# A change to a kernel

A Trainium2 kernel in Tile for eight cores. Each change is traced through the code before it is run; then its result is given, and at the end why.

## The inputs

From the reference program:

~~~python
kernel_name = 'mk_xattn_ffn_d1_seqx_r2_aa3513'
~~~

The reference program's inputs, by name, type and shape, before any split over the cores:

~~~text
x: bfloat16 [8, 512, 512]
ctx_1024: bfloat16 [8, 77, 512]
L0_xattn_Wq: bfloat16 [512, 512]
L0_xattn_bq: bfloat16 [512]
L0_xattn_Wk: bfloat16 [512, 512]
L0_xattn_bk: bfloat16 [512]
L0_xattn_Wv: bfloat16 [512, 512]
L0_xattn_bv: bfloat16 [512]
L0_xattn_Wo: bfloat16 [512, 512]
L0_xattn_bo: bfloat16 [512]
L0_ffn_ln1_weight: bfloat16 [512]
L0_ffn_ln1_bias: bfloat16 [512]
L0_ffn_ln2_weight: bfloat16 [512]
L0_ffn_ln2_bias: bfloat16 [512]
L0_ffn_qkv_weight: bfloat16 [768, 512]
L0_ffn_proj_weight: bfloat16 [512, 512]
L0_ffn_router_weight: bfloat16 [512, 8]
L0_ffn_moe_w1: bfloat16 [8, 512, 1024]
L0_ffn_moe_w2: bfloat16 [8, 1024, 512]
~~~

## The kernel

This version passes the check below.

~~~python
import concourse.bass as bass
from concourse import mybir
from concourse.masks import make_identity
AF = mybir.ActivationFunctionType
OP = mybir.AluOpType
F32 = mybir.dt.float32
BF = mybir.dt.bfloat16
I32 = mybir.dt.int32
U32 = mybir.dt.uint32
ET = mybir.EngineType
AX = mybir.AxisListType
GROUP = [list(range(8))]
EPS = 1e-5
CAP = 1280.0
NEG = -1.0e30
SCALE = 1.0 / (32.0 ** 0.5)
HALF = 256
def input_shard_spec():
    return {}
def kernel(tc, ins, outs):
    nc = tc.nc
    out = outs[0]
    V, S, G, PE = nc.vector, nc.scalar, nc.gpsimd, nc.tensor
    x_rows = ins["x"].rearrange("s (q r) d -> (s q) r d", r=32)
    ctx_rows = ins["ctx_1024"].rearrange("s k d -> (s k) d")
    pid = nc.partition_id()
    with (
        tc.sbuf_pool(name="const", bufs=1) as cp,
        tc.sbuf_pool(name="wts", bufs=1) as wp,
        tc.sbuf_pool(name="keep", bufs=1) as kp,
        tc.psum_pool(name="ps", bufs=1) as pp,
    ):
        nbank = [0]
        def bank(dtype=F32, n=512, i=None):
            if i is None:
                nbank[0] = (nbank[0] + 1) % 8
                i = nbank[0]
            return pp.tile([128, n], dtype, name=f"b{i}")
        ident = cp.tile([128, 128], BF, name="ident")
        make_identity(nc, ident[:])
        ones = cp.tile([128, 128], BF, name="ones")
        V.memset(ones[:], 1.0)
        tri = cp.tile([128, 128], BF, name="tri")
        V.memset(tri[:], 1.0)
        mhalf = cp.tile([128, 4], F32, name="mhalf")
        V.memset(mhalf[:], -0.5)
        mall = cp.tile([77, 8, 3, 4], BF, name="mall")
        V.memset(mall[:], 1.0)
        fall = cp.tile([128, 8, 8], F32, name="fall")
        V.memset(fall[:], 1.0)
        rows = kp.tile([24, 128], BF, name="rows")
        xt = kp.tile([128, 4, 512], BF, name="xt")
        resid = kp.tile([128, 4, 512], F32, name="resid")
        z = kp.tile([128, 4, 512], BF, name="z")
        vecs = kp.tile([128, 24], F32, name="vecs")
        rw = kp.tile([128, 4, 8], BF, name="rw")
        lg = kp.tile([128, 4, 8], F32, name="lg")
        def warm(n, i):
            b = bank(i=i)
            for _ in range(n):
                PE.matmul(b[:], ident[:], ones[:].unsqueeze(1).to_broadcast([128, 4, 128]), start=True, stop=True)
        with tc.sbuf_pool(name="A", bufs=1) as ap_, tc.manual_schedule(engines={ET.PE, ET.DVE, ET.Activation, ET.Pool, ET.SP}):
            a1_cm = tc.sbuf_pool(name="A1", bufs=1)
            a1 = a1_cm.__enter__()
            ctx = a1.tile([77, 512], BF, name="ctx")
            wk = a1.tile([128, 4, 512], BF, name="wA")
            wv = ap_.tile([128, 4, 512], BF, name="wB")
            wq = a1.tile([128, 4, 512], BF, name="wq")
            bvb = ap_.tile([128, 512], BF, name="bvb")
            bob = ap_.tile([128, 512], BF, name="bob")
            qkvr = a1.tile([128, 6, 512], BF, name="qkvr")
            def wview(n):
                return ins[n].rearrange("(k p) d -> p k d", p=128)
            qv = ins["L0_ffn_qkv_weight"].rearrange("(g c d) h -> g d c h", g=4, c=6, d=32)
            for i, n in enumerate(["L0_xattn_bq", "L0_xattn_bk", "L0_ffn_ln1_weight", "L0_ffn_ln1_bias", "L0_ffn_ln2_weight", "L0_ffn_ln2_bias"]):
                nc.scalar.dma_start(rows[4 * i : 4 * i + 4, :], ins[n].rearrange("(m p) -> m p", p=128))
            nc.scalar.dma_start(bvb[:], ins["L0_xattn_bv"][:].partition_broadcast(128))
            nc.scalar.dma_start(bob[:], ins["L0_xattn_bo"][:].partition_broadcast(128))
            nc.scalar.dma_start(rw[:], wview("L0_ffn_router_weight"))
            nc.sync.dma_start(wk[:], wview("L0_xattn_Wk"))
            nc.sync.dma_start(ctx[:], ins["ctx_1024"][bass.ds(pid, 1), :, :].rearrange("a k d -> (a k) d"))
            nc.sync.dma_start(xt[:], x_rows[:, bass.ds(pid * 4, 4), :])
            nc.sync.dma_start(wv[:], wview("L0_xattn_Wv"))
            nc.sync.dma_start(wq[:], wview("L0_xattn_Wq"))
            for g in range(4):
                nc.sync.dma_start(qkvr[32 * g : 32 * g + 32, :, :], qv[g])
            KW = 4 * 77
            kva = a1.tile([128, 8, KW + 528], BF, name="kva")
            cc_cm = tc.collective(replica_groups=GROUP, shared_outs=[kva[:]], sems=1)
            cc = cc_cm.__enter__()
            kvm = a1.tile([128, KW + 528], BF, name="kvm")
            vm = kvm[:, KW:].rearrange("p (h d) -> p h d", h=16)
            G.memset(kvm[:, KW:], 0.0)
            G.memset(vm[0:77, :, 32:33], 1.0)
            G.affine_select(mall[:], mall[:], pattern=[[4, 8], [32, 3], [1, 4]], compare_op=OP.is_ge, fill=0.0, base=0, channel_multiplier=-1)
            maskX = cp.tile([77, 12], BF, name="maskX")
            pid_p = G.partition_id()
            G.tensor_copy(maskX[:], mall[:, bass.ds(pid_p, 1), :, :].rearrange("p a b c -> p (a b c)"))
            warm(14, 7)
            bvec = bank(BF, 1024, i=0)
            PE.transpose(bvec[:, 0:24], rows[:], ident[0:24, 0:24])
            bq, bk = vecs[:, 0:4], vecs[:, 4:8]
            l1w, l1b, l2w, l2b = vecs[:, 8:12], vecs[:, 12:16], vecs[:, 16:20], vecs[:, 20:24]
            ctxT = a1.tile([128, 4, 77], BF, name="ctxT")
            b = bank(BF, 1024, i=1)
            for k in range(4):
                PE.transpose(b[:, k * 128 : k * 128 + 77], ctx[:, k * 128 : k * 128 + 128], ident[0:77, 0:77])
            S.copy(ctxT[:], b[:, 0:512].rearrange("p (k c) -> p k c", k=4)[:, :, 0:77])
            b = bank(i=2)
            for m in range(4):
                for k in range(4):
                    PE.matmul(b[:, m * 77 : m * 77 + 77], wk[:, k, m * 128 : m * 128 + 128], ctxT[:, k, :], start=(k == 0), stop=(k == 3))
            mva = ap_.tile([128, 4, 2], F32, name="mva")
            ra = ap_.tile([128, 4], F32, name="ra")
            def xstats(t):
                st = ap_.tile([128, 6], F32, name=f"sta{t}")
                V.bn_stats(st[:], xt[:, t, :])
                V.bn_aggr(mva[:, t, :], st[:])
                if t == 3:
                    V.tensor_scalar(ra[:], mva[:, :, 1], EPS, None, op0=OP.add)
                    G.tensor_tensor(ra[:], ra[:], mhalf[:], op=OP.pow)
            def xnorm(t):
                xn = a1.tile([128, 512], BF, name=f"xn{t % 2}")
                V.tensor_scalar(xn[:], xt[:, t, :], mva[:, t, 0:1], ra[:, t : t + 1], op0=OP.subtract, op1=OP.mult)
                return xn
            for t in range(4):
                xstats(t)
            V.tensor_copy(vecs[:], bvec[:, 0:24])
            V.tensor_tensor(
                kvm[:, 0:KW].rearrange("p (m c) -> p m c", m=4), b[:, 0:KW].rearrange("p (m c) -> p m c", m=4),
                bk.unsqueeze(2).to_broadcast([128, 4, 77]), op=OP.add,
            )
            b = bank(i=3)
            for k in range(4):
                PE.matmul(b[0:77, :], ctxT[:, k, :], wv[:, k, :], start=(k == 0), stop=(k == 3))
            xn0 = xnorm(0)
            V.tensor_tensor(
                vm[0:77, :, 0:32], b[0:77, :].rearrange("p (h d) -> p h d", h=16), bvb[0:77, :].rearrange("p (h d) -> p h d", h=16), op=OP.add,
            )
            inc = cc.remote_dma_broadcast_einops(kva[:], kvm[:], remote_sem=cc.sems[0], repeat="R p f -> S p R f")
            cc.wait_inc(cc.sems[0], inc, acquire=[kva[:]])
            cc_cm.__exit__(None, None, None)
            wo = ap_.tile([128, 4, 512], BF, name="wB")
            prr = a1.tile([128, 4, 512], BF, name="wA")
            V.tensor_copy(wo[0:1, 0, 0:1], kvm[0:1, KW : KW + 1])
            w1s, w2s = {}, {}
            nc.sync.dma_start(wo[:], wview("L0_xattn_Wo"))
            nc.sync.dma_start(prr[:], wview("L0_ffn_proj_weight"))
            def fetch(e):
                a = w1s[e] = wp.tile([128, 4, 1024], BF, name=f"w1{e % 6}")
                nc.sync.dma_start(a[:], ins["L0_ffn_moe_w1"][e].rearrange("(k p) f -> p k f", p=128))
                c = w2s[e] = wp.tile([128, 8, 512], BF, name=f"w2{e % 6}")
                nc.sync.dma_start(c[:], ins["L0_ffn_moe_w2"][e].rearrange("(k p) f -> p k f", p=128))
            for e in range(6):
                fetch(e)
            xnT = a1.tile([128, 4, 128, 4], BF, name="xnT")
            for t in range(4):
                xn = xn0 if t == 0 else xnorm(t)
                b = bank(BF, 1024, i=4 + t % 2)
                for k in range(4):
                    PE.transpose(b[:, k * 128 : k * 128 + 128], xn[:, k * 128 : k * 128 + 128], ident[:])
                (V.tensor_copy if t == 1 else S.copy)(xnT[:, :, :, t], b[:, 0:512].rearrange("p (k c) -> p k c", k=4))
            QT = a1.tile([128, 4, 512], BF, name="QT")
            for m in range(4):
                b = bank(i=m)
                for k in range(4):
                    PE.matmul(b[:], wq[:, k, m * 128 : m * 128 + 128], xnT[:, k, :, :].rearrange("p c t -> p (c t)"), start=(k == 0), stop=(k == 3))
                if m % 2:
                    V.tensor_scalar(QT[:, m, :], b[:], bq[:, m : m + 1], None, op0=OP.add)
                else:
                    S.activation(QT[:, m, :], b[:], AF.Identity, bias=bq[:, m : m + 1])
            x1 = ap_.tile([128, 4, 512], F32, name="x1")
            for t in range(4):
                G.tensor_tensor(x1[:, t, :], xt[:, t, :], bob[:], op=OP.add)
            WT = ap_.tile([128, 4, 6, 128], BF, name="WT")
            WTu = a1.tile([128, 4, 6, 128], BF, name="WTu")
            l1bc = ap_.tile([128, 4], BF, name="l1bc")
            V.tensor_copy(l1bc[:], l1b)
            for k in range(4):
                b = bank(BF, 1024, i=4 + k)
                for c in range(6):
                    PE.transpose(b[:, c * 128 : c * 128 + 128], qkvr[:, c, k * 128 : k * 128 + 128], ident[:])
                S.copy(WTu[:, k, :, :].rearrange("p c d -> p (c d)"), b[:, 0:768])
                V.tensor_scalar(WT[:, k, :, :].rearrange("p c d -> p (c d)"), b[:, 0:768], l1w[:, k : k + 1], None, op0=OP.mult)
            G.affine_select(tri[:], tri[:], pattern=[[1, 128]], compare_op=OP.is_gt, fill=0.0, base=0, channel_multiplier=-1)
            iota256 = cp.tile([128, HALF], BF, name="iota256")
            G.iota(iota256[:], pattern=[[1, HALF]], base=0, channel_multiplier=0, allow_small_or_imprecise_dtypes=True)
            iotaf = cp.tile([128, HALF], F32, name="iotaf")
            G.iota(iotaf[:], pattern=[[1, HALF]], base=0, channel_multiplier=0, allow_small_or_imprecise_dtypes=True)
            iota8 = cp.tile([128, 8], F32, name="iota8")
            G.iota(iota8[:], pattern=[[1, 8]], base=0, channel_multiplier=0, allow_small_or_imprecise_dtypes=True)
            pi = cp.tile([128, 1], I32, name="pi")
            G.iota(pi[:], pattern=[[0, 1]], base=0, channel_multiplier=1)
            cs = cp.tile([128, 8, 16], F32, name="cs")
            G.iota(cs[:], pattern=[[1, 8], [0, 16]], base=0, channel_multiplier=0, allow_small_or_imprecise_dtypes=True)
            cil = cp.tile([128, 8, 16], F32, name="cil")
            G.iota(cil[:], pattern=[[0, 8], [1, 16]], base=0, channel_multiplier=0, allow_small_or_imprecise_dtypes=True)
            G.affine_select(fall[:], fall[:], pattern=[[1, 8], [-1, 8]], compare_op=OP.is_gt, fill=0.0, base=0, channel_multiplier=0)
            less = cp.tile([128, 8], F32, name="less")
            G.tensor_copy(less[:], fall[:, bass.ds(pid_p, 1), :].rearrange("p a b -> p (a b)"))
            def masks():
                pil = cp.tile([128, 1], I32, name="pil")
                V.tensor_scalar(pil[:], pi[:], 15, None, op0=OP.bitwise_and)
                psi = cp.tile([128, 1], I32, name="psi")
                V.tensor_scalar(psi[:], pi[:], 4, None, op0=OP.arith_shift_right)
                V.tensor_copy(pf[:, 0:1], pil[:])
                V.tensor_copy(pf[:, 1:2], psi[:])
                V.tensor_copy(pf[:, 2:3], pi[:])
                V.tensor_scalar(cs[:], cs[:], pf[:, 1:2], None, op0=OP.is_ge)
                V.tensor_scalar(cil[:], cil[:], pf[:, 0:1], None, op0=OP.is_equal)
                V.tensor_tensor(cs[:], cs[:], cil[:], op=OP.mult)
                V.tensor_scalar(maskB[:], cs[:].rearrange("p a b -> p (a b)"), 1.0, -NEG, op0=OP.subtract, op1=OP.mult)
            pf = cp.tile([128, 3], F32, name="pf")
            maskB = cp.tile([128, 128], BF, name="maskB")
            aoT = ap_.tile([128, 4, 512], BF, name="aoT")
            rall = ap_.tile([128, 8, 16], F32, name="rall")
            def normalise(av, grp, ao):
                for q in range(2):
                    a3 = av[q][:, 0:264].rearrange("p (h d) -> p h d", h=8)
                    V.reciprocal(rall[:, grp, 8 * q : 8 * q + 8], a3[:, :, 32])
                for q in range(2):
                    a3 = av[q][:, 0:264].rearrange("p (h d) -> p h d", h=8)
                    V.tensor_tensor(
                        ao[:, 256 * q : 256 * q + 256].rearrange("p (h d) -> p h d", h=8), a3[:, :, 0:32],
                        rall[:, grp, 8 * q : 8 * q + 8].unsqueeze(2).to_broadcast([128, 8, 32]), op=OP.mult,
                    )
            def xscores(sp):
                pt = (a1.tile([128, 4, 512], BF, name="wq") if sp % 2 else a1.tile([128, 6, 512], BF, name="qkvr"))[0:77, 0:4, :]
                for jj in range(2):
                    bs = [bank(i=2 * jj), bank(i=2 * jj + 1)]
                    for u in range(2):
                        s = 2 * sp + u
                        for m in range(4):
                            c = (u * 4 + m) * 64
                            for j2 in range(2):
                                j = 2 * jj + j2
                                PE.matmul(
                                    bs[j2][0:77, c : c + 64],
                                    kva[32 * j : 32 * j + 32, s, m * 77 : m * 77 + 77],
                                    QT[32 * j : 32 * j + 32, m, s * 64 : s * 64 + 64],
                                    start=True, stop=True,
                                )
                    for j2 in range(2):
                        S.activation(pt[:, 2 * jj + j2, :], bs[j2][0:77, :], AF.Exp, scale=SCALE)
                    pm = pt[:, 2 * jj : 2 * jj + 2, :].rearrange("p j (u i) -> p (j u) i", u=8)[:, :, 0:12]
                    V.tensor_tensor(pm, pm, maskX[:].unsqueeze(1).to_broadcast([77, 16, 12]), op=OP.mult)
                return pt
            def xvalues(sp, pt):
                av = [bank(i=4), bank(i=5)]
                for h in range(16):
                    for u in range(2):
                        c = (u * 4 + h // 4) * 64
                        PE.matmul(
                            av[h // 8][64 * u : 64 * u + 64, (h % 8) * 33 : (h % 8) * 33 + 33],
                            pt[:, h % 4, c : c + 64],
                            kva[0:77, 2 * sp + u, KW + h * 33 : KW + h * 33 + 33],
                            start=True, stop=True, tile_position=(0, 64 * u),
                        )
                ao = a1.tile([128, 512], BF, name=f"ao{sp % 2}")
                normalise(av, sp, ao)
                return ao
            def xtrans(sp, ao):
                b = bank(BF, 1024, i=6)
                for m in range(4):
                    PE.transpose(b[:, m * 128 : m * 128 + 128], ao[:, m * 128 : m * 128 + 128], ident[:])
                V.tensor_copy(aoT[:, :, sp * 128 : sp * 128 + 128], b[:, 0:512].rearrange("p (m c) -> p m c", m=4))
            PT = ap_.tile([128, 4, 512], BF, name="PT")
            def ptrans(m):
                b = bank(BF, 1024, i=7)
                for o in range(4):
                    PE.transpose(b[:, o * 128 : o * 128 + 128], prr[:, o, m * 128 : m * 128 + 128], ident[:])
                V.tensor_copy(PT[:, m, :], b[:, 0:512])
            brow = ap_.tile([1, 768], BF, name="brow")
            l2bb = a1.tile([128, 4, 128], BF, name="l2bb")
            rwl = ap_.tile([128, 4, 8], BF, name="rwl")
            rwb = ap_.tile([128, 8], F32, name="rwb")
            def biases():
                for c0, n in [(0, 4), (4, 2)]:
                    b = bank(i=7)
                    for k in range(4):
                        PE.matmul(b[0:1, 0 : n * 128], l1bc[:, k : k + 1], WTu[:, k, c0 : c0 + n, :].rearrange("p c d -> p (c d)"), start=(k == 0), stop=(k == 3))
                    S.copy(brow[:, c0 * 128 : (c0 + n) * 128], b[0:1, 0 : n * 128])
                V.tensor_copy(l2bb[:], l2b.unsqueeze(2).to_broadcast([128, 4, 128]))
                V.tensor_tensor(rwl[:], rw[:], l2w.unsqueeze(2).to_broadcast([128, 4, 8]), op=OP.mult)
                b = bank(i=7)
                for k in range(4):
                    PE.matmul(b[:, 0:8], l2bb[:, k, :], rw[:, k, :], start=(k == 0), stop=(k == 3))
                V.tensor_copy(rwb[:], b[:, 0:8])
            p0 = xscores(0)
            biases()
            p1 = xscores(1)
            o0 = xvalues(0, p0)
            ptrans(0)
            p2 = xscores(2)
            o1 = xvalues(1, p1)
            xtrans(0, o0)
            ptrans(1)
            p3 = xscores(3)
            o2 = xvalues(2, p2)
            xtrans(1, o1)
            ptrans(2)
            o3 = xvalues(3, p3)
            xtrans(2, o2)
            ptrans(3)
            warm(3, 7)
            xtrans(3, o3)
            masks()
            a1_cm.__exit__(None, None, None)
            a2_cm = tc.sbuf_pool(name="A2", bufs=1, reuse_waits="tile")
            a2 = a2_cm.__enter__()
            hid = ap_.tile([128, 4, 512], F32, name="hid")
            h1 = hid
            mvb = ap_.tile([128, 4, 2], F32, name="mvb")
            rb = ap_.tile([128, 4, 2], F32, name="rb")
            nmr = ap_.tile([128, 4], F32, name="nmr")
            mvc = ap_.tile([128, 4, 2], F32, name="mvc")
            rc = ap_.tile([128, 4], F32, name="rc")
            VS = a2.tile([128, 4, 4, 33], BF, name="VS")
            V.memset(VS[:, :, :, 32:33], 1.0)
            sv = [{} for _ in range(4)]
            def wo_mm(t):
                b = sv[t]["wo"] = bank(i=[0, 2, 3, 0][t])
                for k in range(4):
                    PE.matmul(b[:], aoT[:, k, bass.ds(t, 128, step=4)], wo[:, k, :], start=(k == 0), stop=(k == 3))
            def wo_post(t):
                V.tensor_tensor(x1[:, t, :], sv[t]["wo"][:], x1[:, t, :], op=OP.add)
                st = ap_.tile([128, 6], F32, name=f"stb{t}")
                V.bn_stats(st[:], x1[:, t, :])
                V.bn_aggr(mvb[:, t, :], st[:])
                V.tensor_scalar(rb[:, t, 0:1], mvb[:, t, 1:2], EPS, None, op0=OP.add)
                V.tensor_scalar(rb[:, t, 1:2], mvb[:, t, 1:2], 1.0 + EPS, EPS * EPS, op0=OP.mult, op1=OP.add)
                G.tensor_tensor(rb[:, t, :], rb[:, t, :], mhalf[:, 0:2], op=OP.pow)
            def ln_one(t):
                ln1 = sv[t]["ln1"] = a2.tile([128, 512], BF, name=f"ln1{t % 2}")
                V.tensor_scalar(ln1[:], x1[:, t, :], mvb[:, t, 0:1], rb[:, t, 1:2], op0=OP.subtract, op1=OP.mult)
                G.tensor_scalar(hid[:, t, :], x1[:, t, :], mvb[:, t, 0:1], rb[:, t, 0:1], op0=OP.subtract, op1=OP.mult)
            def ln_tr(t):
                b = bank(BF, 1024, i=1)
                for k in range(4):
                    PE.transpose(b[:, k * 128 : k * 128 + 128], sv[t]["ln1"][:, k * 128 : k * 128 + 128], ident[:])
                lnT = sv[t]["lnT"] = a2.tile([128, 4, 128], BF, name=f"lnT{t % 2}")
                S.copy(lnT[:].rearrange("p k c -> p (k c)"), b[:, 0:512])
            def qkv(t):
                lnT = sv[t]["lnT"]
                qk = sv[t]["qk"] = a2.tile([128, 5, 128], BF, name=f"qk{t % 2}")
                b = bank(i=4)
                for c in range(4):
                    for k in range(4):
                        PE.matmul(b[:, c * 128 : c * 128 + 128], WT[:, k, c, :], lnT[:, k, :], start=(k == 0), stop=False)
                    PE.matmul(b[:, c * 128 : c * 128 + 128], brow[:, c * 128 : c * 128 + 128], ones[0:1, :], start=False, stop=True)
                b2 = bank(i=5)
                for k in range(4):
                    PE.matmul(b2[:, 0:128], WT[:, k, 4, :], lnT[:, k, :], start=(k == 0), stop=False)
                PE.matmul(b2[:, 0:128], brow[:, 512:640], ones[0:1, :], start=False, stop=True)
                for k in range(4):
                    PE.matmul(b2[:, 128:256], lnT[:, k, :], WT[:, k, 5, :], start=(k == 0), stop=False)
                PE.matmul(b2[:, 128:256], ones[0:1, :], brow[:, 640:768], start=False, stop=True)
                S.copy(qk[:, 0:4, :].rearrange("p c d -> p (c d)"), b[:])
                V.tensor_copy(qk[:, 4, :], b2[:, 0:128])
                V.tensor_copy(VS[:, t, :, 0:32], b2[:, 128:256].rearrange("p (g d) -> p g d", g=4))
            def scores(t):
                qk = sv[t]["qk"]
                bs = [None] * 4
                for g in [2, 3, 0, 1]:
                    bs[g] = bank(i=4 + g)
                    PE.matmul(bs[g][:], ident[:], maskB[:].unsqueeze(1).to_broadcast([128, 4, 128]), start=True, stop=False)
                for g in range(4):
                    PE.matmul(bs[g][:], qk[32 * g : 32 * g + 32, 4, :], qk[32 * g : 32 * g + 32, 0:4, :], start=False, stop=True)
                pu = sv[t]["pu"] = a2.tile([128, 4, 512], BF, name=f"pu{t % 2}")
                for g in range(4):
                    S.activation(pu[:, g, :], bs[g][:], AF.Exp, scale=SCALE)
            def values(t):
                av = [bank(i=2), bank(i=3)]
                for h in range(16):
                    g, m = h // 4, h % 4
                    PE.matmul(
                        av[h // 8][:, (h % 8) * 33 : (h % 8) * 33 + 33], sv[t]["pu"][:, g, m * 128 : m * 128 + 128], VS[:, t, g, :],
                        start=True, stop=True,
                    )
                ao = sv[t]["ao"] = a2.tile([128, 512], BF, name=f"ap{t % 2}")
                normalise(av, 4 + t, ao)
            def ao_tr(t):
                b = bank(BF, 1024, i=1)
                for m in range(4):
                    PE.transpose(b[:, m * 128 : m * 128 + 128], sv[t]["ao"][:, m * 128 : m * 128 + 128], ident[:])
                ao2 = sv[t]["ao2"] = a2.tile([128, 4, 128], BF, name=f"ao2{t % 2}")
                S.copy(ao2[:].rearrange("p m c -> p (m c)"), b[:, 0:512])
            def proj(t):
                b = bank(i=0)
                for m in range(4):
                    PE.matmul(b[:], sv[t]["ao2"][:, m, :], PT[:, m, :], start=(m == 0), stop=(m == 3))
                V.tensor_tensor(h1[:, t, :], b[:], hid[:, t, :], op=OP.add)
                st = ap_.tile([128, 6], F32, name=f"stc{t}")
                V.bn_stats(st[:], h1[:, t, :])
                V.bn_aggr(mvc[:, t, :], st[:])
                V.tensor_scalar(rc[:, t : t + 1], mvc[:, t, 1:2], EPS, None, op0=OP.add)
                G.tensor_tensor(rc[:, t : t + 1], rc[:, t : t + 1], mhalf[:, 0:1], op=OP.pow)
            def ln_two(t):
                V.tensor_scalar(z[:, t, :], h1[:, t, :], mvc[:, t, 0:1], rc[:, t : t + 1], op0=OP.subtract, op1=OP.mult)
                G.tensor_tensor(resid[:, t, :], h1[:, t, :], x1[:, t, :], op=OP.add)
            def z_tr(t):
                b = bank(BF, 1024, i=6)
                for k in range(4):
                    PE.transpose(b[:, k * 128 : k * 128 + 128], z[:, t, k * 128 : k * 128 + 128], ident[:])
                xT = sv[t]["xT"] = a2.tile([128, 4, 128], BF, name=f"xT{t % 2}")
                S.copy(xT[:].rearrange("p k c -> p (k c)"), b[:, 0:512])
            def logits(t):
                b = bank(i=7)
                for k in range(4):
                    PE.matmul(b[:, 0:8], sv[t]["xT"][:, k, :], rwl[:, k, :], start=(k == 0), stop=(k == 3))
                V.tensor_tensor(lg[:, t, :], b[:, 0:8], rwb[:], op=OP.add)
            for t in range(3):
                wo_mm(t)
            stages = [(7, ln_two), (8, logits), (6, proj), (5, ao_tr), (4, values), (2, qkv), (3, scores), (7, z_tr), (1, ln_one), (1, ln_tr), (0, wo_post)]
            for step in range(12):
                for off, f in stages:
                    if 0 <= step - off < 4:
                        f(step - off)
                if step == 0:
                    wo_mm(3)
            a2_cm.__exit__(None, None, None)
        m8 = kp.tile([128, 4, 8], F32, name="m8")
        ix = kp.tile([128, 4, 8], U32, name="ix")
        for t in range(4):
            V.max(m8[:, t, :], lg[:, t, :])
            V.max_index(ix[:, t, :], m8[:, t, :], lg[:, t, :])
        ixf = kp.tile([128, 4, 2], F32, name="ixf")
        V.tensor_copy(ixf[:], ix[:, :, 0:2])
        oh = [kp.tile([128, 4, 8], F32, name=f"oh{i}") for i in range(2)]
        for i in range(2):
            V.tensor_tensor(oh[i][:], iota8[:].unsqueeze(1).to_broadcast([128, 4, 8]), ixf[:, :, i : i + 1].to_broadcast([128, 4, 8]), op=OP.is_equal)
        M = kp.tile([128, 4, 8], F32, name="M")
        V.tensor_tensor(M[:], oh[0][:], oh[1][:], op=OP.add)
        Ms = kp.tile([128, 3, 8], BF, name="Ms")
        V.tensor_tensor(Ms[:, 0:2, :], M[:, bass.ds(0, 2, step=2), :], M[:, bass.ds(1, 2, step=2), :], op=OP.add)
        V.tensor_tensor(Ms[:, 2, :], Ms[:, 0, :], Ms[:, 1, :], op=OP.add)
        b = bank(i=7)
        PE.matmul(b[:, 0:16], tri[:], Ms[:, 0:2, :].rearrange("p a e -> p (a e)"), start=True, stop=True)
        PE.matmul(b[:, 16:32], ones[:], Ms[:, 0:2, :].rearrange("p a e -> p (a e)"), start=True, stop=True)
        cf = kp.tile([1, 3, 16], F32, name="cf")
        ci = kp.tile([1, 16, 3], I32, name="ci")
        V.tensor_scalar(cf[:, 0, :], b[0:1, 16:32], 1.0, None, op0=OP.max)
        V.tensor_scalar(cf[:, 1, :], b[0:1, 16:32], 128.0, 127.0, op0=OP.is_gt, op1=OP.mult)
        V.tensor_scalar(cf[:, 2, :], b[0:1, 16:32], 128.0, 511.0, op0=OP.is_gt, op1=OP.mult)
        V.tensor_scalar(cf[:, 1:3, :], cf[:, 1:3, :], 1.0, None, op0=OP.add)
        V.tensor_copy(ci[:], cf[:].rearrange("p a b -> p b a"))
        R = kp.tile([128, 4, 8], F32, name="R")
        R4 = R[:].rearrange("p (a u) e -> p a u e", u=2)
        M4 = M[:].rearrange("p (a u) e -> p a u e", u=2)
        rk = b[:, 0:16].rearrange("p (a e) -> p a e", a=2)
        V.tensor_scalar(R4[:, :, 0, :], rk, 1.0, None, op0=OP.add)
        V.tensor_tensor(R4[:, :, 1, :], R4[:, :, 0, :], M4[:, :, 0, :], op=OP.add)
        V.tensor_tensor(R[:], R[:], M[:], op=OP.mult)
        V.tensor_scalar(R[:], R[:], -1.0, None, op0=OP.add)
        allc = kp.tile([128, 8, 8], BF, name="allc")
        with tc.collective(replica_groups=GROUP, shared_outs=[allc[:]], sems=1) as cc:
            (recv,) = cc.sems
            inc = cc.remote_dma_broadcast_einops(allc[:], Ms[:, 2, :], remote_sem=recv, repeat="R p e -> S p R e")
            cc.wait_inc(recv, inc, acquire=[allc[:]])
        dd = kp.tile([128, 4, 1], F32, name="dd")
        V.tensor_tensor(dd[:], m8[:, :, 1:2], m8[:, :, 0:1], op=OP.subtract)
        ee = kp.tile([128, 4, 1], F32, name="ee")
        S.activation(ee[:], dd[:], AF.Exp)
        p1 = kp.tile([128, 4, 1], F32, name="p1")
        V.tensor_scalar(p1[:], ee[:], 1.0, None, op0=OP.add)
        V.reciprocal(p1[:], p1[:])
        p2 = kp.tile([128, 4, 1], F32, name="p2")
        V.tensor_tensor(p2[:], p1[:], ee[:], op=OP.mult)
        pe_ = kp.tile([128, 4, 8], F32, name="pe_")
        V.tensor_tensor(oh[0][:], oh[0][:], p1[:].to_broadcast([128, 4, 8]), op=OP.mult)
        V.tensor_tensor(oh[1][:], oh[1][:], p2[:].to_broadcast([128, 4, 8]), op=OP.mult)
        V.tensor_tensor(pe_[:], oh[0][:], oh[1][:], op=OP.add)
        pre = kp.tile([128, 4, 8], F32, name="pre")
        V.memset(pre[:, 0, :], 0.0)
        for t in range(3):
            V.tensor_tensor(pre[:, t + 1, :], pre[:, t, :], M[:, t, :], op=OP.add)
        tot = kp.tile([128, 8], F32, name="tot")
        V.tensor_reduce(tot[:], allc[:].rearrange("p r e -> p e r"), axis=AX.X, op=OP.add)
        totb = kp.tile([128, 8], BF, name="totb")
        V.tensor_copy(totb[:], tot[:])
        lessc = kp.tile([128, 8, 8], F32, name="lessc")
        V.tensor_tensor(lessc[:], allc[:], less[:].unsqueeze(2).to_broadcast([128, 8, 8]), op=OP.mult)
        lsum = kp.tile([128, 8], F32, name="lsum")
        V.tensor_reduce(lsum[:], lessc[:].rearrange("p r e -> p e r"), axis=AX.X, op=OP.add)
        b = bank(i=6)
        PE.matmul(b[:, 0:8], tri[:], totb[:], start=True, stop=True)
        V.tensor_tensor(lsum[:], lsum[:], b[:, 0:8], op=OP.add)
        ok = kp.tile([128, 4, 8], F32, name="ok")
        V.tensor_tensor(ok[:], pre[:], lsum[:].unsqueeze(1).to_broadcast([128, 4, 8]), op=OP.add)
        V.tensor_scalar(ok[:], ok[:], CAP, None, op0=OP.is_lt)
        TW = kp.tile([128, 4, 8, 3], BF, name="TW")
        V.tensor_tensor(TW[:, :, :, 2], pe_[:], ok[:], op=OP.mult)
        V.tensor_copy(TW[:, :, :, 0], pf[:, 2:3].unsqueeze(1).to_broadcast([128, 4, 8]))
        for t in range(4):
            V.memset(TW[:, t, :, 1], float(128 * (t % 2)))
        with tc.sbuf_pool(name="B", bufs=1) as bp, tc.sbuf_pool(name="By", bufs=3) as by:
            yT = [bp.tile([128, 4, HALF], BF, name=f"yT{i}") for i in range(2)]
            for i in range(2):
                G.memset(yT[i][:], 0.0)
            every = bp.tile([128, 8, 4, 512], BF, name="every")
            out_rows = out.rearrange("s (q r) d -> (s q) r d", r=32).rearrange("p (c t) d -> p c t d", t=4)
            skip = "the counts were clamped when they were stored"
            steps = [(0, e) for e in range(8)] + [(1, e) for e in range(7, -1, -1)]
            N = len(steps)
            st = [{} for _ in steps]
            STs = [bp.tile([128, 8, 2, HALF], BF, name=f"ST{i}") for i in range(2)]
            tks = [bp.tile([128, 16, 4], F32, name=f"tk{i}") for i in range(2)]
            def load(eng, cols, cv):
                _, v = nc.values_load_multi_w_load_instructions(cv[:, 0:cols], engines=[eng], min_val=1, max_val=512, skip_runtime_bounds_check_because=skip)
                return v
            def sel(n):
                hf, e = steps[n]
                d = st[n]
                q = n % 8
                rp, rpt, rpw = PE.shape_register(q), PE.shape_register(8 + q), PE.shape_register(16 + q)
                rv, rvw = V.shape_register(q), V.shape_register(8 + q)
                rs = S.shape_register(q)
                cv = ci[0:1, 8 * hf + e, :]
                c, w128, w512 = load(ET.PE, 3, cv)
                PE.move_shape([rp, rpt, rpw], [[(1, c)], [(1, w128)], [(1, w512)]])
                c, w128, w512 = load(ET.DVE, 3, cv)
                V.move_shape([rv, rvw], [[(1, c)], [(1, w512)]])
                (c,) = load(ET.Activation, 1, cv)
                S.move_shape([rs], [[(1, c), (HALF, 2)]])
                d.update(rp=rp, rpt=rpt, rpw=rpw, rv=rv, rvw=rvw, rs=rs, e=e, hf=hf)
                d["ST"] = STs[hf][:, e, :, :]
                d["X"] = bp.tile([128, 4, HALF], BF, name=f"xe{n % 2}")
                d["H"] = bp.tile([128, 8, HALF], BF, name=f"hT{n % 2}")
            def onehot(n):
                hf, e = steps[n]
                for u in range(2):
                    V.tensor_scalar(STs[hf][:, e, u, :], iota256[:], R[:, 2 * hf + u, e : e + 1], None, op0=OP.is_equal)
            def dispatch(n, kk):
                d = st[n]
                b = bank(i=2)
                for k2 in range(2):
                    k = 2 * kk + k2
                    for u in range(2):
                        PE.matmul(
                            b[:, k2 * HALF : k2 * HALF + HALF].shape_from_register(d["rp"]), z[:, 2 * d["hf"] + u, k * 128 : k * 128 + 128],
                            d["ST"][:, u, :].shape_from_register(d["rp"]), start=(u == 0), stop=(u == 1),
                        )
                for k2 in range(2):
                    k = 2 * kk + k2
                    V.tensor_scalar(
                        d["X"][:, k, :].shape_from_register(d["rv"]), b[:, k2 * HALF : k2 * HALF + HALF].shape_from_register(d["rv"]),
                        l2w[:, k : k + 1], l2b[:, k : k + 1], op0=OP.mult, op1=OP.add,
                    )
            def fc1(n, ff):
                d = st[n]
                b = bank(i=3 + ff % 2)
                for f2 in range(2):
                    f = 2 * ff + f2
                    for k in range(4):
                        PE.matmul(
                            b[:, f2 * HALF : f2 * HALF + HALF].shape_from_register(d["rp"]), w1s[d["e"]][:, k, f * 128 : f * 128 + 128],
                            d["X"][:, k, :].shape_from_register(d["rp"]), start=(k == 0), stop=(k == 3),
                        )
                S.activation(
                    d["H"][:, 2 * ff : 2 * ff + 2, :].rearrange("p a b -> p (a b)").shape_from_register(d["rs"]),
                    b[:].shape_from_register(d["rs"]), AF.Gelu_apprx_tanh,
                )
            def fc2(n, hh):
                d = st[n]
                b = bank(i=5 + hh)
                for h2 in range(2):
                    h = 2 * hh + h2
                    for f in range(8):
                        PE.matmul(
                            b[:, h2 * HALF : h2 * HALF + HALF].shape_from_register(d["rp"]), w2s[d["e"]][:, f, h * 128 : h * 128 + 128],
                            d["H"][:, f, :].shape_from_register(d["rp"]), start=(f == 0), stop=(f == 7),
                        )
                S.activation(
                    yT[n % 2][:, 2 * hh : 2 * hh + 2, :].rearrange("p a b -> p (a b)").shape_from_register(d["rs"]),
                    b[:].shape_from_register(d["rs"]), AF.Copy,
                )
            def slots(hf):
                b = bank(i=7)
                for e in range(8):
                    for j in range(2):
                        c = (2 * e + j) * 4
                        for u in range(2):
                            PE.matmul(b[:, c : c + 3], STs[hf][:, e, u, j * 128 : j * 128 + 128], TW[:, 2 * hf + u, e, :], start=(u == 0), stop=(u == 1))
                tk = tks[hf]
                V.tensor_copy(tk[:, :, 0:3], b[:, 0:64].rearrange("p (a c) -> p a c", c=4)[:, :, 0:3])
                V.tensor_tensor(tk[:, :, 0:1], tk[:, :, 0:1], tk[:, :, 1:2], op=OP.add)
            def weigh(n):
                d = st[n]
                tk = tks[d["hf"]]
                W = d["W"] = by.tile([128, 2, HALF], BF, name="W")
                for j in range(2):
                    a = 2 * d["e"] + j
                    (G if j else V).tensor_scalar(W[:, j, :], iotaf[:], tk[:, a, 0:1], tk[:, a, 2:3], op0=OP.is_equal, op1=OP.mult)
            def back(n):
                d = st[n]
                Y = yT[n % 2]
                y = d["y"] = by.tile([128, 2, 512], BF, name="y")
                b = bank(BF, 1024, i=7)
                for h in range(4):
                    PE.transpose(b[:, h * 128 : h * 128 + 128], Y[:, h, 0:128], ident[:])
                for h in range(4):
                    PE.matmul(b[:, 512 + h * 128 : 640 + h * 128].shape_from_register(d["rpt"]), Y[:, h, 128:256], ident[:].shape_from_register(d["rpt"]), start=True, stop=True, is_transpose=True)
                V.tensor_copy(y[:, 0, :], b[:, 0:512])
                V.tensor_copy(y[:, 1, :].shape_from_register(d["rvw"]), b[:, 512:1024].shape_from_register(d["rvw"]))
            acc = {}
            def combine(n):
                d = st[n]
                first, last = n % 8 == 0, n % 8 == 7
                if first:
                    acc[0], acc[1] = bank(i=0), bank(i=1)
                for u in range(2):
                    PE.matmul(acc[u][:], d["W"][:, 0, u * 128 : u * 128 + 128], d["y"][:, 0, :], start=first, stop=False)
                    PE.matmul(acc[u][:].shape_from_register(d["rpw"]), d["W"][:, 1, u * 128 : u * 128 + 128], d["y"][:, 1, :].shape_from_register(d["rpw"]), start=False, stop=last)
                if last:
                    t0 = 2 * d["hf"]
                    with tc.collective(replica_groups=GROUP, shared_outs=[every[:, :, t0, :], every[:, :, t0 + 1, :]], sems=2) as cc:
                        for u in range(2):
                            t = t0 + u
                            fin = bp.tile([128, 512], BF, name=f"fin{u}")
                            V.tensor_tensor(fin[:], acc[u][:], resid[:, t, :], op=OP.add)
                            inc = cc.remote_dma_broadcast_einops(every[:, :, t, :], fin[:], remote_sem=cc.sems[u], repeat="R p f -> S p R f")
                            cc.wait_inc(cc.sems[u], inc, acquire=[every[:, :, t, :]])
                            nc.sync.dma_start(out_rows[:, :, t, :], every[:, :, t, :])
            with tc.manual_schedule(engines={ET.PE, ET.DVE, ET.Activation}):
                sel(0)
                onehot(0)
                sel(1)
                dispatch(0, 0)
                onehot(1)
                dispatch(0, 1)
                onehot(2)
                extra = {0: [3, 4], 1: [5, 6], 2: [7], 3: [8, 9], 4: [10, 11], 5: [12, 13], 6: [14, 15]}
                for n in range(N + 3):
                    nxt, one, two = n + 1 < N, n < N, 1 <= n <= N
                    if n + 2 < N:
                        sel(n + 2)
                    if n == 3:
                        weigh(0)
                    if 3 <= n <= N + 1:
                        weigh(n - 2)
                    if nxt:
                        dispatch(n + 1, 0)
                    if one:
                        fc1(n, 0)
                        fc1(n, 1)
                    if two:
                        fc2(n - 1, 0)
                    if nxt:
                        dispatch(n + 1, 1)
                    if one:
                        fc1(n, 2)
                        fc1(n, 3)
                    for m in extra.get(n, []):
                        onehot(m)
                    if two:
                        fc2(n - 1, 1)
                    if 2 <= n <= N + 1:
                        back(n - 2)
                    if n >= 3:
                        combine(n - 3)
                    if n in (2, 7):
                        slots(n // 7)
                    e = {1: 6, 2: 7, 9: 1, 10: 0}.get(n)
                    if e is not None:
                        fetch(e)
~~~

## The check

Each version is built for the chip and then run in the instruction-level simulator with its race detector on. The run must end, and the outputs must be finite and agree with the reference within bounds. A version can fail by a data race, a semaphore race, a deadlock, NaN or inf, wrong values, a read of memory that it has not written, or a refusal by the build. The simulator fills memory that was never written with NaN and refuses most reads of bytes that still belong to an earlier tile. Tile gives a tile its slot at its first write; tiles of one tag take their slots in the order in which the code first writes them, while other ready work may be reordered; a deadlock over slots is found when the kernel is built.

## Change 1, to the kernel above

~~~diff
--- before.py
+++ after.py
@@ -120,7 +120,7 @@
                     V.tensor_scalar(ra[:], mva[:, :, 1], EPS, None, op0=OP.add)
                     G.tensor_tensor(ra[:], ra[:], mhalf[:], op=OP.pow)
             def xnorm(t):
-                xn = a1.tile([128, 512], BF, name=f"xn{t % 2}")
+                xn = a1.tile([128, 512], BF, name=f"xn{t}")
                 V.tensor_scalar(xn[:], xt[:, t, :], mva[:, t, 0:1], ra[:, t : t + 1], op0=OP.subtract, op1=OP.mult)
                 return xn
             for t in range(4):
@@ -133,6 +133,7 @@
             b = bank(i=3)
             for k in range(4):
                 PE.matmul(b[0:77, :], ctxT[:, k, :], wv[:, k, :], start=(k == 0), stop=(k == 3))
+            warm(2, 1)
             xn0 = xnorm(0)
             V.tensor_tensor(
                 vm[0:77, :, 0:32], b[0:77, :].rearrange("p (h d) -> p h d", h=16), bvb[0:77, :].rearrange("p (h d) -> p h d", h=16), op=OP.add,
@@ -156,11 +157,15 @@
             xnT = a1.tile([128, 4, 128, 4], BF, name="xnT")
             for t in range(4):
                 xn = xn0 if t == 0 else xnorm(t)
-                b = bank(BF, 1024, i=4 + t % 2)
+                b = bank(BF, 1024, i=4 + t)
                 for k in range(4):
                     PE.transpose(b[:, k * 128 : k * 128 + 128], xn[:, k * 128 : k * 128 + 128], ident[:])
-                (V.tensor_copy if t == 1 else S.copy)(xnT[:, :, :, t], b[:, 0:512].rearrange("p (k c) -> p k c", k=4))
+                S.copy(xnT[:, :, :, t], b[:, 0:512].rearrange("p (k c) -> p k c", k=4))
             QT = a1.tile([128, 4, 512], BF, name="QT")
+            WT = ap_.tile([128, 4, 6, 128], BF, name="WT")
+            WTu = a1.tile([128, 4, 6, 128], BF, name="WTu")
+            l1bc = ap_.tile([128, 4], BF, name="l1bc")
+            V.tensor_copy(l1bc[:], l1b)
             for m in range(4):
                 b = bank(i=m)
                 for k in range(4):
@@ -169,19 +174,14 @@
                     V.tensor_scalar(QT[:, m, :], b[:], bq[:, m : m + 1], None, op0=OP.add)
                 else:
                     S.activation(QT[:, m, :], b[:], AF.Identity, bias=bq[:, m : m + 1])
+                b = bank(BF, 1024, i=4 + m)
+                for c in range(6):
+                    PE.transpose(b[:, c * 128 : c * 128 + 128], qkvr[:, c, m * 128 : m * 128 + 128], ident[:])
+                S.copy(WTu[:, m, :, :].rearrange("p c d -> p (c d)"), b[:, 0:768])
+                V.tensor_scalar(WT[:, m, :, :].rearrange("p c d -> p (c d)"), b[:, 0:768], l1w[:, m : m + 1], None, op0=OP.mult)
             x1 = ap_.tile([128, 4, 512], F32, name="x1")
             for t in range(4):
                 G.tensor_tensor(x1[:, t, :], xt[:, t, :], bob[:], op=OP.add)
-            WT = ap_.tile([128, 4, 6, 128], BF, name="WT")
-            WTu = a1.tile([128, 4, 6, 128], BF, name="WTu")
-            l1bc = ap_.tile([128, 4], BF, name="l1bc")
-            V.tensor_copy(l1bc[:], l1b)
-            for k in range(4):
-                b = bank(BF, 1024, i=4 + k)
-                for c in range(6):
-                    PE.transpose(b[:, c * 128 : c * 128 + 128], qkvr[:, c, k * 128 : k * 128 + 128], ident[:])
-                S.copy(WTu[:, k, :, :].rearrange("p c d -> p (c d)"), b[:, 0:768])
-                V.tensor_scalar(WT[:, k, :, :].rearrange("p c d -> p (c d)"), b[:, 0:768], l1w[:, k : k + 1], None, op0=OP.mult)
             G.affine_select(tri[:], tri[:], pattern=[[1, 128]], compare_op=OP.is_gt, fill=0.0, base=0, channel_multiplier=-1)
             iota256 = cp.tile([128, HALF], BF, name="iota256")
             G.iota(iota256[:], pattern=[[1, HALF]], base=0, channel_multiplier=0, allow_small_or_imprecise_dtypes=True)
@@ -191,27 +191,31 @@
             G.iota(iota8[:], pattern=[[1, 8]], base=0, channel_multiplier=0, allow_small_or_imprecise_dtypes=True)
             pi = cp.tile([128, 1], I32, name="pi")
             G.iota(pi[:], pattern=[[0, 1]], base=0, channel_multiplier=1)
-            cs = cp.tile([128, 8, 16], F32, name="cs")
-            G.iota(cs[:], pattern=[[1, 8], [0, 16]], base=0, channel_multiplier=0, allow_small_or_imprecise_dtypes=True)
-            cil = cp.tile([128, 8, 16], F32, name="cil")
+            cs = a1.tile([128, 8, 16], F32, name="cs")
+            G.iota(cs[:], pattern=[[1, 8], [0, 16]], base=16, channel_multiplier=0, allow_small_or_imprecise_dtypes=True)
+            cil = a1.tile([128, 8, 16], F32, name="cil")
             G.iota(cil[:], pattern=[[0, 8], [1, 16]], base=0, channel_multiplier=0, allow_small_or_imprecise_dtypes=True)
             G.affine_select(fall[:], fall[:], pattern=[[1, 8], [-1, 8]], compare_op=OP.is_gt, fill=0.0, base=0, channel_multiplier=0)
             less = cp.tile([128, 8], F32, name="less")
             G.tensor_copy(less[:], fall[:, bass.ds(pid_p, 1), :].rearrange("p a b -> p (a b)"))
+            pf = cp.tile([128, 1], F32, name="pf")
+            maskL = ap_.tile([128, 128], BF, name="maskL")
+            maskR = ap_.tile([128, 128], BF, name="maskR")
             def masks():
-                pil = cp.tile([128, 1], I32, name="pil")
-                V.tensor_scalar(pil[:], pi[:], 15, None, op0=OP.bitwise_and)
-                psi = cp.tile([128, 1], I32, name="psi")
-                V.tensor_scalar(psi[:], pi[:], 4, None, op0=OP.arith_shift_right)
-                V.tensor_copy(pf[:, 0:1], pil[:])
-                V.tensor_copy(pf[:, 1:2], psi[:])
-                V.tensor_copy(pf[:, 2:3], pi[:])
-                V.tensor_scalar(cs[:], cs[:], pf[:, 1:2], None, op0=OP.is_ge)
-                V.tensor_scalar(cil[:], cil[:], pf[:, 0:1], None, op0=OP.is_equal)
-                V.tensor_tensor(cs[:], cs[:], cil[:], op=OP.mult)
-                V.tensor_scalar(maskB[:], cs[:].rearrange("p a b -> p (a b)"), 1.0, -NEG, op0=OP.subtract, op1=OP.mult)
-            pf = cp.tile([128, 3], F32, name="pf")
-            maskB = cp.tile([128, 128], BF, name="maskB")
+                pr = cp.tile([128, 1], I32, name="pr")
+                V.tensor_scalar(pr[:], pi[:], 31, None, op0=OP.bitwise_and)
+                prf = cp.tile([128, 2], F32, name="prf")
+                V.tensor_copy(prf[:, 0:1], pr[:])
+                V.tensor_copy(pf[:], pi[:])
+                V.tensor_scalar(prf[:, 1:2], prf[:, 0:1], 24.0, None, op0=OP.is_equal)
+                lt = a1.tile([128, 128], F32, name="lt")
+                c2, c1 = cs[:].rearrange("p a b -> p (a b)"), cil[:].rearrange("p a b -> p (a b)")
+                V.tensor_scalar(lt[:], c2, prf[:, 0:1], None, op0=OP.is_lt)
+                V.tensor_scalar(c2, c2, prf[:, 0:1], prf[:, 1:2], op0=OP.is_equal, op1=OP.add)
+                V.tensor_scalar(c1, c1, prf[:, 0:1], None, op0=OP.is_equal)
+                V.tensor_tensor(maskL[:], c1, c2, op=OP.add)
+                V.tensor_tensor(lt[:], lt[:], c1, op=OP.subtract)
+                V.tensor_scalar(maskR[:], lt[:], NEG, None, op0=OP.mult)
             aoT = ap_.tile([128, 4, 512], BF, name="aoT")
             rall = ap_.tile([128, 8, 16], F32, name="rall")
             def normalise(av, grp, ao):
@@ -256,7 +260,7 @@
                             kva[0:77, 2 * sp + u, KW + h * 33 : KW + h * 33 + 33],
                             start=True, stop=True, tile_position=(0, 64 * u),
                         )
-                ao = a1.tile([128, 512], BF, name=f"ao{sp % 2}")
+                ao = a1.tile([128, 512], BF, name=f"xn{sp % 2}")
                 normalise(av, sp, ao)
                 return ao
             def xtrans(sp, ao):
@@ -269,9 +273,9 @@
                 b = bank(BF, 1024, i=7)
                 for o in range(4):
                     PE.transpose(b[:, o * 128 : o * 128 + 128], prr[:, o, m * 128 : m * 128 + 128], ident[:])
-                V.tensor_copy(PT[:, m, :], b[:, 0:512])
-            brow = ap_.tile([1, 768], BF, name="brow")
-            l2bb = a1.tile([128, 4, 128], BF, name="l2bb")
+                S.copy(PT[:, m, :], b[:, 0:512])
+            brow = ap_.tile([128, 768], BF, name="brow")
+            G.memset(brow[:], 0.0)
             rwl = ap_.tile([128, 4, 8], BF, name="rwl")
             rwb = ap_.tile([128, 8], F32, name="rwb")
             def biases():
@@ -279,32 +283,33 @@
                     b = bank(i=7)
                     for k in range(4):
                         PE.matmul(b[0:1, 0 : n * 128], l1bc[:, k : k + 1], WTu[:, k, c0 : c0 + n, :].rearrange("p c d -> p (c d)"), start=(k == 0), stop=(k == 3))
-                    S.copy(brow[:, c0 * 128 : (c0 + n) * 128], b[0:1, 0 : n * 128])
-                V.tensor_copy(l2bb[:], l2b.unsqueeze(2).to_broadcast([128, 4, 128]))
+                    S.copy(brow[0:1, c0 * 128 : (c0 + n) * 128], b[0:1, 0 : n * 128])
+                l2bb = a1.tile([128, 512], BF, name="xn2")[:].rearrange("p (k c) -> p k c", k=4)
+                V.tensor_copy(l2bb, l2b.unsqueeze(2).to_broadcast([128, 4, 128]))
                 V.tensor_tensor(rwl[:], rw[:], l2w.unsqueeze(2).to_broadcast([128, 4, 8]), op=OP.mult)
                 b = bank(i=7)
                 for k in range(4):
                     PE.matmul(b[:, 0:8], l2bb[:, k, :], rw[:, k, :], start=(k == 0), stop=(k == 3))
                 V.tensor_copy(rwb[:], b[:, 0:8])
             p0 = xscores(0)
-            biases()
             p1 = xscores(1)
             o0 = xvalues(0, p0)
-            ptrans(0)
             p2 = xscores(2)
             o1 = xvalues(1, p1)
             xtrans(0, o0)
-            ptrans(1)
             p3 = xscores(3)
+            biases()
             o2 = xvalues(2, p2)
             xtrans(1, o1)
-            ptrans(2)
             o3 = xvalues(3, p3)
             xtrans(2, o2)
+            masks()
+            ptrans(0)
+            ptrans(1)
+            warm(2, 0)
+            xtrans(3, o3)
+            ptrans(2)
             ptrans(3)
-            warm(3, 7)
-            xtrans(3, o3)
-            masks()
             a1_cm.__exit__(None, None, None)
             a2_cm = tc.sbuf_pool(name="A2", bufs=1, reuse_waits="tile")
             a2 = a2_cm.__enter__()
@@ -347,23 +352,23 @@
                 for c in range(4):
                     for k in range(4):
                         PE.matmul(b[:, c * 128 : c * 128 + 128], WT[:, k, c, :], lnT[:, k, :], start=(k == 0), stop=False)
-                    PE.matmul(b[:, c * 128 : c * 128 + 128], brow[:, c * 128 : c * 128 + 128], ones[0:1, :], start=False, stop=True)
+                    PE.matmul(b[:, c * 128 : c * 128 + 128], brow[:, c * 128 : c * 128 + 128], ones[:], start=False, stop=True)
                 b2 = bank(i=5)
                 for k in range(4):
                     PE.matmul(b2[:, 0:128], WT[:, k, 4, :], lnT[:, k, :], start=(k == 0), stop=False)
-                PE.matmul(b2[:, 0:128], brow[:, 512:640], ones[0:1, :], start=False, stop=True)
+                PE.matmul(b2[:, 0:128], brow[:, 512:640], ones[:], start=False, stop=True)
                 for k in range(4):
                     PE.matmul(b2[:, 128:256], lnT[:, k, :], WT[:, k, 5, :], start=(k == 0), stop=False)
-                PE.matmul(b2[:, 128:256], ones[0:1, :], brow[:, 640:768], start=False, stop=True)
+                PE.matmul(b2[:, 128:256], ones[:], brow[:, 640:768], start=False, stop=True)
                 S.copy(qk[:, 0:4, :].rearrange("p c d -> p (c d)"), b[:])
                 V.tensor_copy(qk[:, 4, :], b2[:, 0:128])
                 V.tensor_copy(VS[:, t, :, 0:32], b2[:, 128:256].rearrange("p (g d) -> p g d", g=4))
             def scores(t):
                 qk = sv[t]["qk"]
                 bs = [None] * 4
-                for g in [2, 3, 0, 1]:
+                for g in range(4):
                     bs[g] = bank(i=4 + g)
-                    PE.matmul(bs[g][:], ident[:], maskB[:].unsqueeze(1).to_broadcast([128, 4, 128]), start=True, stop=False)
+                    PE.matmul(bs[g][:], maskL[32 * g : 32 * g + 32, :], maskR[32 * g : 32 * g + 32, :].unsqueeze(1).to_broadcast([32, 4, 128]), start=True, stop=False)
                 for g in range(4):
                     PE.matmul(bs[g][:], qk[32 * g : 32 * g + 32, 4, :], qk[32 * g : 32 * g + 32, 0:4, :], start=False, stop=True)
                 pu = sv[t]["pu"] = a2.tile([128, 4, 512], BF, name=f"pu{t % 2}")
@@ -411,8 +416,8 @@
                 V.tensor_tensor(lg[:, t, :], b[:, 0:8], rwb[:], op=OP.add)
             for t in range(3):
                 wo_mm(t)
-            stages = [(7, ln_two), (8, logits), (6, proj), (5, ao_tr), (4, values), (2, qkv), (3, scores), (7, z_tr), (1, ln_one), (1, ln_tr), (0, wo_post)]
-            for step in range(12):
+            stages = [(4, logits), (1, qkv), (0, wo_post), (3, proj), (2, values), (1, scores), (2, ao_tr), (3, ln_two), (0, ln_one), (0, ln_tr), (3, z_tr)]
+            for step in range(8):
                 for off, f in stages:
                     if 0 <= step - off < 4:
                         f(step - off)
@@ -490,7 +495,7 @@
         V.tensor_scalar(ok[:], ok[:], CAP, None, op0=OP.is_lt)
         TW = kp.tile([128, 4, 8, 3], BF, name="TW")
         V.tensor_tensor(TW[:, :, :, 2], pe_[:], ok[:], op=OP.mult)
-        V.tensor_copy(TW[:, :, :, 0], pf[:, 2:3].unsqueeze(1).to_broadcast([128, 4, 8]))
+        V.tensor_copy(TW[:, :, :, 0], pf[:].unsqueeze(1).to_broadcast([128, 4, 8]))
         for t in range(4):
             V.memset(TW[:, t, :, 1], float(128 * (t % 2)))
         with tc.sbuf_pool(name="B", bufs=1) as bp, tc.sbuf_pool(name="By", bufs=3) as by:
~~~

### Trace

1. The diff, hunk by hunk.
 - `xnorm` tag becomes `xn{t}`: four 1 KiB slots in `a1`.
 - `warm(2, 1)` is added on bank 1.
 - The xn transposes use banks 4..7, and all four copies go to S.
 - The `WT`/`WTu` loop is merged into the `QT` loop (banks m and 4+m), and `l1bc` moves earlier.
 - `cs` and `cil` move to `a1`, with `cs` at base 16; `pf` shrinks to one column; `maskB` is replaced by `maskL` and `maskR`.
 - `ao` takes tags xn0/xn1, and `l2bb` takes tag xn2.
 - `brow` becomes [128, 768] with a G memset; ptrans copies on S.
 - `biases`, `masks` and `ptrans` move; `warm(2, 0)` is added.
 - The bias matmuls use K=128, and the mask matmuls use K=32.
 - `stages` is a new table of 8 steps.
 - `TW` reads `pf[:]`.

2. Does the 32-row factorisation equal the old mask? The old `maskB` at key p=(pa,pb), query (a,b) is 0 if a>=pa and b==pb, else -1e30. In the new code, with r = p & 31:
 - `cs` = 16+a and `cil` = b.
 - `lt` = [16+a<r].
 - `c2` = [16+a==r]+[r==24].
 - `c1` = [b==r].
 - maskL[r] = [pb==r]+[16+pa==r]+[r==24].
 - maskR[r] = NEG·([16+a<r]-[b==r]).
 
 Summing over r:
 - Rows 0..15 give -NEG·[pb==b].
 - Rows 16..23 give NEG·[a<pa].
 - Row 24 gives NEG, since 16+a is at most 23.
 - Rows 25..31 have maskL 0 and finite maskR.
 
 The total is NEG·(1-[b==pb]+[a<pa]). In the allowed case +X and -X are the same bf16 magnitude, so they cancel exactly in fp32. Elsewhere it is -X or -2X, finite, and Exp gives 0. Key is the PSUM partition and query the column in both forms, so the mask agrees.

3. Are the operands of `masks` legal and written first? `pi` is written by G.iota before `masks()`. `pr` is I32 from a bitwise_and with 31. `prf` is F32, and its two columns are pointer scalars of one dtype, as the Trainium skill's VectorE page requires. `lt` is computed from `c2` before `c2` is overwritten in place, and `maskL` reads `c1` and `c2` after. All two-input operands start at partition 0. `pf` receives `pi` before `TW` reads it, and [128,1] unsqueezed broadcasts to [128,4,8] as the old slice did.

4. Mask matmuls: `maskL[32 * g : 32 * g + 32, :]` and `maskR` start at the same partition 32g. The rhs is [32,4,128] into [128,512], one full bank. Could two row tiles meet in one bank? Bank 4+g receives its mask from row tile g and then the qk product from row tile g again; other g go to other banks. The Trainium skill's PSUM page makes different row tiles in one bank the hazard, and here none share one. `start=True` comes once per bank, then `start=False, stop=True` over the same columns.

5. K=128 bias: rows 1..127 of `brow` must be zero. `G.memset(brow[:], 0.0)` precedes `S.copy(brow[0:1, ...])` in code, and Tile orders that write-after-write. Both copies (columns 0..511 and 512..767) fill row 0. The product with `ones[:]` therefore adds row 0 alone, in either operand order.

6. Tags xn0..xn3. Does a new tile wait on an old one read later?
 - The xn tiles are last read by transposes before `xscores`.
 - `o0` takes xn0 and `o1` takes xn1.
 - `o2` (xn0) is written after `xtrans(0, o0)`.
 - `o3` (xn1) is written after `xtrans(1, o1)`.
 - `l2bb` takes xn2 after xn2's transposes.
 
 The shapes all hold 512 bf16. `pt` tags: p2 (qkvr) follows `xvalues(0, p0)`, and p3 (wq) follows `xvalues(1, p1)`. Each release comes before the next first write.

7. Banks up to the attention.
 - `warm(2, 1)` follows the ctxT copy that frees bank 1, and QT m=1 is the next user.
 - The xn transposes take banks 4, 5, 6, 7, each read by an S.copy issued before the QT loop.
 - QT m=0 takes bank 0 after `vecs` was copied from `bvec`.
 - Inside the loop, bank 4+m is reused after the xnT copy of t=m, already in S's stream.
 - For m=3, QT uses bank 3 after the V add into `vm`, and WT uses bank 7.
 
 `l1w` and `l1bc` need only `vecs`, which is written earlier. `biases` then uses bank 7, freed by WT m=3, and reads `WTu` and `l1bc`, written long before. The four ptrans share bank 7, each followed by its S.copy. `warm(2, 0)` follows the Exp reads of bank 0.

8. The stage table, per tile t:
 - Step t: wo_post, ln_one, ln_tr.
 - Step t+1: qkv, scores.
 - Step t+2: values, ao_tr.
 - Step t+3: proj, ln_two, z_tr.
 - Step t+4: logits.
 
 The last is t=3 at step 7, covered by `range(8)`. The order inside a step keeps each producer first: qkv before scores, values before ao_tr, proj before ln_two before z_tr, ln_one before ln_tr.

9. Could a bank held by `wo_mm` block a later stage?
 - `wo_mm(3)` takes bank 0 after wo_post(0) in step 0.
 - values(0) at step 2 wants banks 2 and 3; wo_post(1) ran in step 1, and wo_post(2) stands earlier in step 2.
 - proj(0) at step 3 wants bank 0; wo_post(3) stands earlier in step 3.
 
 Middle step 4: logits(0) uses bank 7 and is read at once; qkv(3) uses 4 and 5; proj(1) uses 0; values(2) uses 2 and 3; scores(3) uses 4..7, after the qkv copies; ao_tr(2) uses 1; z_tr(1) uses 6, after the Exps. Every wait points backwards in code.

10. Double-buffered SBUF tags:
 - `lnT` lives from step t to t+1, and its slot is rewritten at t+2.
 - `pu` lives from t+1 to t+2, rewritten at t+3.
 - `ao2` lives from t+2 to t+3, rewritten at t+4.
 - `xT` lives from t+3 to t+4, rewritten at t+5.
 
 `ln1`, `qk` and `ap` are consumed within one step.

11. Space: `a1` gains xn2, xn3, cs, cil, lt (3584 B) and loses ao0, ao1, l2bb (3072 B). `ap_` gains 512 B, and `cp` loses about 1.3 KB. `brow` costs the same bytes per partition, so the sum does not grow. `cs` and `cil` are last touched in `masks()`, before `a1_cm.__exit__`. How `reuse_waits="tile"` orders A2 over those bytes lies outside the printed lines, and A2's use of it is unchanged.

12. Weighing: no fault was found in values, slots, banks or waits. The riskiest new access is the K=32 mask matmul into banks 4..7, closed by `bs[g] = bank(i=4 + g)` keeping one row tile per bank and by the exact cancellation in step 2. Next is the compressed stage table, closed by wo_post standing ahead of proj and values. The version is expected to pass.

Verdict before the run: it passes the check (chance of passing: 90 in 100).

### Result

The version passed the check.

## Why change 1 passed

A near version deadlocked:

~~~text
concourse.bass_interp.DeadlockException: Deadlock detected!
Tile b3_977 (needed by I-986, InstMatmult from kernel.py::381) is waiting for a slot of tag 'b3' (without tag= or offset=, a tile's tag is its name) of pool 'ps' (bufs=1); all of that tag's slots are held by b3_843.
Tile w10_1757 (needed by I-1758, InstDMACopy from kernel.py::152) is waiting for a slot of tag 'w10' (without tag= or offset=, a tile's tag is its name) of pool 'wts' (bufs=1); all of that tag's slots are held by w10_257.
[cut]
~~~

From that version to this one:

~~~diff
--- before.py
+++ after.py
@@ -417,5 +417,5 @@
             for t in range(3):
                 wo_mm(t)
-            stages = [(4, logits), (1, qkv), (3, proj), (2, values), (0, wo_post), (1, scores), (2, ao_tr), (3, ln_two), (0, ln_one), (0, ln_tr), (3, z_tr)]
+            stages = [(4, logits), (1, qkv), (0, wo_post), (3, proj), (2, values), (1, scores), (2, ao_tr), (3, ln_two), (0, ln_one), (0, ln_tr), (3, z_tr)]
             for step in range(8):
                 for off, f in stages:
~~~

The likeliest place to break was the shortened attention pipeline. `wo_mm` leaves tile t's result in bank `[0, 2, 3, 0][t]` until `wo_post(t)` reads it. In the new table `values` runs at offset 2 and `proj` at offset 3, so `values(0)` meets `wo_post(2)` in step 2 and `proj(0)` meets `wo_post(3)` in step 3. Putting `(0, wo_post)` before both makes DVE read banks 3 and 0 before they are wanted again.

The near version, with `(2, values)` ahead of `(0, wo_post)`, shows what that prevents. In step 2 PE's `values(0)` needs a new b3 tile while `wo_mm(2)` holds the old one. The release, `wo_post(2)`, follows `normalise` in DVE's fixed order, and `normalise` needs the values. The message says `Tile b3_977` waits on `b3_843`; these are likely those two tiles. The `w10` line is likely a consequence, since expert 0's weights are released only by PE work behind the stall. Bank 0 would have closed the same way in step 3 (not run).

The rule is one slot per PSUM tag (`bufs=1`) plus code order under `tc.manual_schedule`; the code and message give it. The earlier passing kernel ran `wo_post` last but had `values` at offset 4 and `proj` at 6, so the banks were already free.

The trace in hindsight. Step 9 decided it: it asks whether a bank held by `wo_mm` could block a later stage, and closes it with `wo_post(2)` earlier in step 2 and `wo_post(3)` earlier in step 3, the very order the near version lacked. Recounts agree: step 11's 3584 B gained against 3072 B lost, step 2's total NEG·(1-[b==pb]+[a<pa]), step 10's slot lifetimes. Step 11 left how `reuse_waits="tile"` orders A2 to unprinted lines; the pass shows no fault there in the simulator and settles nothing about the chip.

To carry over. When stage offsets in a manually scheduled pipeline are shortened, check for each single-slot PSUM tag that the old tile's last reader is issued, on its engine, before any work there that depends on the tag's next writer.
